# AdaLN block with gated linear recurrence and top-2 expert feed-forward

A Trainium2 kernel in Tile, and a series of changes to it. Each change is traced through the code, then its result is given.

The kernel runs eight 512-token blocks, four per batch. Each is normalised on VectorE, transposed on TensorE, modulated into an `hw` tile on ScalarE, gated, and scanned by `tensor_tensor_scan` in `recur`, each scan after a batch's first starting from the previous block's last column. Router logits then pick two experts per token; GPSIMD scatters token rows into the DRAM tensor `xs`, and `items` fetches 128-row tiles, runs each through its expert and scatters the result into `ys`, which `finish` sums. Until `last_root`, calls through `V`, `G`, `S` and `M` are pinned to program order by `tc.keep_in_program_order`. Semaphores follow from tracked tile accesses, and each pool tag has a fixed number of slots, freed when a tile's last accessor is done.

## The inputs

The reference program's inputs, by name, type and shape:

~~~text
L0_attn_x: float32 [2, 2048, 128]
L0_attn_a_param: float32 [128]
L0_attn_w_in: float32 [8, 16, 16]
L0_attn_w_a: float32 [8, 16, 16]
L0_ffn_rw1: float32 [128, 512]
L0_ffn_rb1: float32 [512]
L0_ffn_rw2: float32 [512, 8]
L0_ffn_rb2: float32 [8]
L0_ffn_w1: float32 [8, 128, 512]
L0_ffn_b1: float32 [8, 512]
L0_ffn_w2: float32 [8, 512, 128]
L0_ffn_b2: float32 [8, 128]
L0_c: float32 [2, 128]
L0_wmod: float32 [128, 768]
~~~

## The kernel

This version passes the check below.

~~~python
from contextlib import ExitStack
import concourse.bass as bass
import concourse.tile as tile
from concourse import mybir
from concourse.bass import ds, ts
from concourse.masks import make_identity
from concourse._compat import with_exitstack
F32 = mybir.dt.float32
BF16 = mybir.dt.bfloat16
I32 = mybir.dt.int32
AF = mybir.ActivationFunctionType
ALU = mybir.AluOpType
AX = mybir.AxisListType
PSUM = bass.MemoryType.PSUM
DRAM = bass.MemoryType.DRAM
ENG = mybir.EngineType
P = 128
TB = 512
NS = TB // P
EPS = 1e-5
C_SCAN = 8.0
F32_MAX = 3.4028234e38
TOPK = 2
MAGIC = 0x5F3759DF
ROW = 132
@with_exitstack
def adaln_block_kernel(
    ctx: ExitStack,
    tc: tile.TileContext,
    x: bass.AP,
    head: bass.AP,
    wmod: bass.AP,
    rw1: bass.AP,
    tail: bass.AP,
    w1: bass.AP,
    w2: bass.AP,
    out: bass.AP,
):
    nc = tc.nc
    B, T, D = x.shape
    E, HC = w2.shape[1:3]
    HID = HC * P
    BS = (head.shape[1] - B - 1) // 2
    NH = D // BS
    N = B * T
    NB = N // TB
    BPB = T // TB
    NT = N // P
    NCH = 2 * B
    CT = NT // NCH
    BPC = NB // NCH
    R = N + P
    END = E * R
    assert D == P and T % TB == 0 and HID % P == 0 and B == 2
    def tiles_of(tokens, whole):
        rows_ = TOPK * tokens
        return -(-(rows_ - E * (P - 1)) // P) if whole else (rows_ + E * (P - 1)) // P
    HAVE = [tiles_of((c + 1) * CT * P, c + 1 < NCH) for c in range(NCH)]
    LIST = [h - l for l, h in zip([0] + HAVE, HAVE)]
    NF = tiles_of(N - CT * P, False)
    xf = x.flatten_outer_dims().rearrange("(t p) d -> p t d", p=P)
    outf = out.flatten_outer_dims().rearrange("(t p) d -> p t d", p=P)
    const = ctx.enter_context(tc.tile_pool(name="const", bufs=1))
    tok = ctx.enter_context(tc.tile_pool(name="tok", bufs=1))
    small = ctx.enter_context(tc.tile_pool(name="small", bufs=2))
    work = ctx.enter_context(tc.tile_pool(name="work", bufs=2))
    rec = ctx.enter_context(tc.tile_pool(name="rec", bufs=5))
    ffn = ctx.enter_context(tc.tile_pool(name="ffn", bufs=3))
    dram = ctx.enter_context(tc.tile_pool(name="dram", bufs=1, space=DRAM))
    p_h = ctx.enter_context(tc.tile_pool(name="p_h", bufs=4, space=PSUM))
    p_o = ctx.enter_context(tc.tile_pool(name="p_o", bufs=2, space=PSUM))
    p_t = ctx.enter_context(tc.tile_pool(name="p_t", bufs=2, space=PSUM))
    head_sb = const.tile([P, B + 1 + 2 * BS], F32, name="head_sb")
    nc.sync.dma_start(head_sb, head)
    cond_sb, ap_sb = head_sb[:, :B], head_sb[:, B : B + 1]
    wg = head_sb[:, B + 1 :].rearrange("p (j e) -> p j e", j=2)
    x_sb = tok.tile([P, NT, D], F32, name="x_sb")
    wmod_sb = ffn.tile([P, NS, TOPK, D], F32, tag="yl", name="wmod_sb", bufs=2)
    wmod_sb = wmod_sb.rearrange("p s k d -> p (s k d)")[:, : 6 * D]
    for blk in range(NB):
        nc.sync.dma_start(x_sb[:, ts(blk, NS), :], xf[:, ts(blk, NS), :])
        if blk == 0:
            nc.sync.dma_start(wmod_sb, wmod)
    rw1_sb = const.tile([P, HID], F32, name="rw1_sb")
    nc.sync.dma_start(rw1_sb, rw1)
    tail_sb = const.tile([P, HC + HC * E + E], F32, name="tail_sb")
    nc.sync.dma_start(tail_sb, tail)
    rb1_sb = tail_sb[:, :HC]
    rb2_sb = tail_sb[:, HC + HC * E :]
    rw2_sb = const.tile([P, HC, 32], F32, name="rw2_sb")
    nc.gpsimd.memset(rw2_sb, 0.0)
    nc.gpsimd.tensor_copy(
        rw2_sb[:, :, :E], tail_sb[:, HC : HC + HC * E].rearrange("p (c e) -> p c e", c=HC)
    )
    WC = HID + HC + D
    wc_sb = const.tile([P, E, WC], F32, name="wc_sb")
    nc.sync.dma_start(wc_sb, w1)
    w2_sb = const.tile([P, E, HC, D], F32, name="w2_sb")
    nc.sync.dma_start(w2_sb, w2)
    ident = const.tile([P, P], F32, name="ident")
    make_identity(nc, ident)
    mask = const.tile([P, NH, BS], F32, name="mask")
    nc.gpsimd.memset(mask, 1.0)
    nc.gpsimd.affine_select(
        out=mask, in_=mask, pattern=[[-BS, NH], [0, BS]], compare_op=ALU.is_ge,
        fill=0.0, base=0, channel_multiplier=1,
    )
    nc.gpsimd.affine_select(
        out=mask, in_=mask, pattern=[[BS, NH], [0, BS]], compare_op=ALU.is_ge,
        fill=0.0, base=BS - 1, channel_multiplier=-1,
    )
    def iota_f(name, shape, pattern, base, mult):
        t = const.tile(shape, F32, name=name)
        nc.gpsimd.iota(
            t, pattern=pattern, base=base, channel_multiplier=mult,
            allow_small_or_imprecise_dtypes=True,
        )
        return t
    NLM = -(-max(LIST) // 4) * 4
    eidx = iota_f("eidx", [P, E], [[1, E]], -E, 0)
    ebase = iota_f("ebase", [P, E], [[R, E]], 0, 0)
    iidx = iota_f("iidx", [1, NLM], [[1, NLM]], 0, 0)
    irow = iota_f("irow", [1, NLM], [[P, NLM]], 0, 0)
    didx = const.tile([P, NT, TOPK], I32, name="didx")
    nc.gpsimd.iota(
        didx, pattern=[[TOPK * P, NT], [1, TOPK]], base=0, channel_multiplier=TOPK
    )
    scratch = const.tile([P, 1], F32, name="scratch")
    tiny = const.tile([P, 1], F32, name="tiny")
    nc.vector.memset(tiny, 1e-30)
    mhalf = const.tile([P, 1], F32, name="mhalf")
    nc.vector.memset(mhalf, -0.5)
    ones_f = const.tile([P, P], F32, name="ones_f")
    nc.vector.memset(ones_f, 1.0)
    ones_b = const.tile([P, P], BF16, name="ones_b")
    nc.vector.memset(ones_b, 1.0)
    after = const.tile([P, P], BF16, name="after")
    nc.gpsimd.memset(after, -1.0)
    nc.gpsimd.affine_select(
        out=after, in_=after, pattern=[[-1, P]], compare_op=ALU.is_ge,
        fill=0.0, base=0, channel_multiplier=1,
    )
    carry = const.tile([P, E, CT], F32, name="carry")
    nc.vector.memset(carry, 1.0)
    nc.vector.memset(carry[:, :, 0:1], 0.0)
    pad = const.tile([P, ROW], F32, name="pad")
    nc.gpsimd.memset(pad, 0.0)
    nowhere = const.tile([P, 1], I32, name="nowhere")
    nc.gpsimd.iota(nowhere, pattern=[[0, 1]], base=TOPK * N, channel_multiplier=0)
    nc.gpsimd.tensor_copy(pad[:, D : D + 1].bitcast(I32), nowhere)
    wbd = const.tile([P, 2, NH, BS], F32, name="wbd")
    for j in range(2):
        nc.gpsimd.tensor_tensor(
            wbd[:, j], mask, wg[:, j, :].unsqueeze(1).to_broadcast([P, NH, BS]), ALU.mult
        )
    class Pinned:
        def __init__(self, engine):
            self.engine = engine
        def __getattr__(self, name):
            f = getattr(self.engine, name)
            return lambda *args, **kw: tc.keep_in_program_order(f(*args, **kw))
    V, G, S, M = (Pinned(e) for e in (nc.vector, nc.gpsimd, nc.scalar, nc.tensor))
    act = S.activation
    def weave(*chains):
        chains = list(chains)
        while chains:
            for ch in list(chains):
                if next(ch, ch) is ch:
                    chains.remove(ch)
    def run(chain):
        for _ in chain:
            pass
    SA, CA, GA, SB, CB, GB = range(6)
    act(scratch, tiny, AF.Exp)
    sc = const.tile([P, B], F32, name="sc")
    act(sc, cond_sb, AF.Tanh, scale=0.5)
    mod = const.tile([P, 6, B], F32, name="mod")
    hga = const.tile([P, B], F32, name="hga")
    pm = p_t.tile([P, 6, B], F32, tag="pt", name="pm")
    G.tensor_scalar(sc, sc, 0.5, 0.5, ALU.mult, ALU.add)
    G.tensor_tensor(sc, sc, cond_sb, ALU.mult)
    for j in range(6):
        M.matmul(pm[:, j, :], wmod_sb[:, ts(j, D)], sc, start=True, stop=True)
    def modulation():
        S.copy(mod, pm)
        for j in (CA, CB):
            G.tensor_scalar(mod[:, j, :], mod[:, j, :], 1.0, 1.0, ALU.mult, ALU.add)
    def last_gates():
        for j in (GA, GB):
            sgn = small.tile([P, B], F32, tag="sgn", name=f"sgn_{j}")
            yield V.tensor_scalar(sgn, mod[:, j, :], 0.0, 2.0, ALU.is_ge, ALU.mult)
            mag = small.tile([P, B], F32, tag="mag", name=f"mag_{j}")
            yield V.scalar_tensor_tensor(
                mag, mod[:, j, :], -1.0, mod[:, j, :], ALU.mult, ALU.max
            )
            yield V.tensor_scalar_max(mag, mag, 0.25)
            yield V.scalar_tensor_tensor(mod[:, j, :], sgn, -1.0, mag, ALU.add, ALU.mult)
            if j == GA:
                yield V.tensor_scalar_mul(hga, mod[:, GA, :], 0.5)
    gbb = const.tile([P, B, D], F32, name="gbb")
    def spread():
        for b in range(B):
            dg = small.tile([P, P], F32, tag="dg", name=f"dg_{b}")
            nc.vector.tensor_scalar_mul(dg, ident, mod[:, GB, b : b + 1])
            pg = p_t.tile([P, D], F32, tag="pt", name="pg")
            nc.tensor.matmul(pg, ones_f, dg, start=True, stop=True)
            nc.scalar.copy(gbb[:, b, :], pg)
    rate = const.tile([P, 3], F32, name="rate")
    u = small.tile([P, 1], F32, tag="u", name="u")
    V.scalar_tensor_tensor(u, ap_sb, -1.0, ap_sb, ALU.mult, ALU.max)
    act(u, u, AF.Exp, scale=-1.0)
    def rates():
        z = small.tile([P, 1], F32, tag="z", name="z")
        yield V.tensor_scalar_add(z, u, 2.0)
        yield V.reciprocal(z, z)
        yield V.tensor_mul(z, z, u)
        z2 = small.tile([P, 1], F32, tag="z2", name="z2")
        yield V.tensor_mul(z2, z, z)
        poly = small.tile([P, 1], F32, tag="poly", name="poly")
        yield V.tensor_scalar(poly, z2, 1.0 / 15, 1.0 / 13, ALU.mult, ALU.add)
        for k in (11, 9, 7, 5, 3, 1):
            yield V.tensor_scalar(poly, poly, z2, 1.0 / k, ALU.mult, ALU.add)
        yield V.tensor_mul(poly, poly, z)
        yield V.tensor_scalar_mul(poly, poly, 2.0)
        yield V.scalar_tensor_tensor(poly, ap_sb, 0.0, poly, ALU.max, ALU.add)
        yield V.tensor_scalar_mul(rate[:, 0:1], poly, -C_SCAN / 2)
        yield V.tensor_scalar_mul(rate[:, 1:2], poly, C_SCAN / 4)
        yield V.tensor_scalar_add(rate[:, 2:3], rate[:, 1:2], 1e-30)
    rows = [
        tok.tile([P, CT, TOPK, ROW], F32, name=f"rows_{c}") for c in range(NCH)
    ]
    xs = dram.tile([END + P, ROW], F32, name="xs")
    ys = dram.tile([TOPK * N, D], F32, name="ys")
    def apart(ins, *groups, joins=None):
        for group in groups:
            tc.declare_no_dep(ins.ins, group=group, reason="distinct rows")
        if joins is not None:
            tc.add_to_no_dep_group(joins, ins.ins)
    def xs_groups(lo):
        return [f"xs{c}" for c in range(lo, NCH + 1)]
    written = [[] for _ in range(NCH + 1)]
    def behind(ins, others):
        for other in others:
            tc.add_manual_dep(
                ins.ins, other.ins.name,
                mybir.DependencyInfo(mybir.DependencyClass.Sync, mybir.DependencyReason.DATA),
                reason="rows of a tile",
            )
    for c in range(NCH):
        for k in range(TOPK):
            nc.gpsimd.tensor_copy(
                rows[c][:, :, k, D].bitcast(I32), didx[:, ts(c, CT), k]
            )
            nc.gpsimd.memset(rows[c][:, :, k, D + 2 :], 0.0)
    written[NCH].append(nc.sync.dma_start(xs[END:, :], pad))
    apart(written[NCH][-1], joins=f"xs{NCH}")
    mv1 = tok.tile([P, NT, 2], F32, name="mv1")
    rstd1 = tok.tile([P, NT], F32, name="rstd1")
    nmr1 = tok.tile([P, NT], F32, name="nmr1")
    mv2 = tok.tile([P, NT, 2], F32, name="mv2")
    rstd2 = tok.tile([P, NT], F32, name="rstd2")
    def stats(src, mv):
        sts = [small.tile([P, 6], F32, tag="bnst", name="bnst", bufs=8) for _ in range(NS)]
        for s in range(NS):
            yield V.bn_stats(sts[s], src[:, s, :])
        for s in range(NS):
            yield V.bn_aggr(mv[:, s, :], sts[s])
    def inv_std(mv, rstd):
        n = mv.shape[1]
        def tmp(tag):
            return small.tile([P, n], F32, tag=f"{tag}{n}", name=tag)
        v, y, t, w = tmp("nv"), tmp("ny"), tmp("nt"), tmp("nw")
        yield V.tensor_scalar_add(v, mv[:, :, 1], EPS)
        yi = y.bitcast(I32)
        yield V.tensor_single_scalar(yi, v.bitcast(I32), 1, ALU.arith_shift_right)
        yield V.tensor_scalar(yi, yi, -1.0, float(MAGIC), ALU.mult, ALU.add)
        yield V.tensor_mul(t, y, y)
        yield V.scalar_tensor_tensor(t, t, -0.5, v, ALU.mult, ALU.mult)
        yield V.scalar_tensor_tensor(y, t, 1.5, y, ALU.add, ALU.mult)
        yield V.tensor_mul(t, y, y)
        yield V.tensor_mul(w, t, v)
        yield V.tensor_scalar(t, w, 0.375, -1.25, ALU.mult, ALU.add)
        yield V.tensor_mul(t, t, w)
        yield V.scalar_tensor_tensor(rstd, t, 1.875, y, ALU.add, ALU.mult)
    def inv_std_g(mv, rstd):
        n = mv.shape[1]
        v = small.tile([P, n], F32, tag=f"gv{n}", name="gv")
        G.tensor_scalar(v, mv[:, :, 1], 1.0, EPS, ALU.mult, ALU.add)
        G.tensor_tensor(rstd, v, mhalf.to_broadcast([P, n]), ALU.pow)
    def evac_mod(dst, pt, b, js, jc):
        return act(
            dst, pt, AF.Identity, bias=mod[:, js, b : b + 1], scale=mod[:, jc, b : b + 1]
        )
    hw, ga, tau, ta, txs, pxa = {}, {}, {}, {}, {}, {}
    def stats_in(b, k):
        blk = b * BPB + k
        return stats(x_sb[:, ts(blk, NS), :], mv1[:, ts(blk, NS), :])
    def root_in(b, ks):
        sl = slice((b * BPB + ks[0]) * NS, (b * BPB + ks[-1] + 1) * NS)
        return (inv_std_g if b == 0 else inv_std)(mv1[:, sl, :], rstd1[:, sl])
    xns = {}
    def norm_in(b, k, eng):
        if eng is G:
            sl = ts(b * BPB + k, NS)
            G.tensor_tensor(nmr1[:, sl], mv1[:, sl, 0], rstd1[:, sl], ALU.mult)
            G.tensor_scalar(nmr1[:, sl], nmr1[:, sl], -1.0, 0.0, ALU.mult, ALU.add)
        xns[b, k] = xn = work.tile([P, NS, D], F32, tag="xn", name="xn", bufs=4)
        for s in range(NS):
            t = (b * BPB + k) * NS + s
            if eng is V:
                yield V.tensor_scalar(
                    xn[:, s, :], x_sb[:, t, :], mv1[:, t, 0:1], rstd1[:, t : t + 1],
                    ALU.subtract, ALU.mult,
                )
            else:
                yield G.tensor_scalar(
                    xn[:, s, :], x_sb[:, t, :], rstd1[:, t : t + 1], nmr1[:, t : t + 1],
                    ALU.mult, ALU.add,
                )
    def enter(b, k):
        pt = p_t.tile([P, TB], F32, tag="pt", name="pt_n")
        xn = xns.pop((b, k))
        for s in range(NS):
            M.transpose(pt[:, ts(s, P)], xn[:, s, :], ident)
        hw[b, k] = rec.tile([P, TB], F32, tag="hw", name="hw", bufs=7)
        evac_mod(hw[b, k], pt, b, SA, CA)
    def gates(b, k):
        px = p_h.tile([P, TB], F32, tag="ph", name="px")
        M.matmul(
            px, wbd[:, 0].rearrange("p h e -> p (h e)"), hw[b, k], start=True, stop=True
        )
        pa = p_h.tile([P, TB], F32, tag="ph", name="pa")
        M.matmul(
            pa, wbd[:, 1].rearrange("p h e -> p (h e)"), hw[b, k], start=True, stop=True
        )
        pxa[b, k] = px, pa
    def tanhs(b, k):
        px, pa = pxa.pop((b, k))
        tx = work.tile([P, TB], F32, tag="tx", name="tx")
        act(tx, px, AF.Tanh, scale=0.5)
        ta[b, k] = work.tile([P, TB], F32, tag="ta", name="ta")
        act(ta[b, k], pa, AF.Tanh, scale=0.5)
        txs[b, k] = tx
    def gated(b, k):
        g, tx = hga[:, b : b + 1], txs.pop((b, k))
        G.tensor_scalar(tx, tx, g, g, ALU.mult, ALU.add)
        G.tensor_tensor(hw[b, k], tx, hw[b, k], ALU.mult)
    def decay(b, k):
        ga[b, k] = rec.tile([P, TB], F32, tag="ga", name="ga")
        act(ga[b, k], ta[b, k], AF.Exp, bias=rate[:, 0:1], scale=rate[:, 0:1])
        tau[b, k] = rec.tile([P, TB], F32, tag="tau", name="tau")
        act(tau[b, k], ta[b, k], AF.Tanh, bias=rate[:, 2:3], scale=rate[:, 1:2])
    def drive(b, k):
        V.scalar_tensor_tensor(hw[b, k], ga[b, k], 1.0, hw[b, k], ALU.add, ALU.mult)
    def root(b, k):
        return act(tau[b, k], tau[b, k], AF.Sqrt)
    ends, pys = {}, {}
    def recur(b, k):
        yield V.tensor_mul(hw[b, k], hw[b, k], tau[b, k])
        y = work.tile([P, TB], F32, tag="y", name="y")
        yield V.tensor_tensor_scan(
            y, ga[b, k], hw[b, k],
            0.0 if k == 0 else ends[b][:, TB - 1 : TB], ALU.mult, ALU.add,
        )
        ends[b] = y
        pys[b, k] = p_o.tile([P, NS, D], F32, tag="po", name="pt_y")
        for s in range(NS):
            M.transpose(pys[b, k][:, s, :], y[:, ts(s, P)], ident)
    h2, prs = {}, {}
    def stats_out(b, k):
        blk = b * BPB + k
        x2 = x_sb[:, ts(blk, NS), :]
        yield V.tensor_add(x2, x2, pys.pop((b, k)))
        yield from stats(x2, mv2[:, ts(blk, NS), :])
    def root_out(b, k):
        blk = b * BPB + k
        f = inv_std_g if b == 0 else inv_std
        return f(mv2[:, ts(blk, NS), :], rstd2[:, ts(blk, NS)])
    def norm_out(b, k):
        pt = prs[b, k] = p_t.tile([P, TB], F32, tag="pt", name="pt_r")
        for s in range(NS):
            t = (b * BPB + k) * NS + s
            xn = work.tile([P, D], F32, tag="xn2", name="xn2", bufs=6)
            yield V.tensor_scalar(
                xn, x_sb[:, t, :], mv2[:, t, 0:1], rstd2[:, t : t + 1],
                ALU.subtract, ALU.mult,
            )
            M.transpose(pt[:, ts(s, P)], xn, ident)
    def modulate(b, k):
        h2[b, k] = work.tile([P, TB], F32, tag="h2", name="h2", bufs=4)
        evac_mod(h2[b, k], prs.pop((b, k)), b, SB, CB)
    logits = tok.tile([P, NT, E], F32, name="logits")
    def route(b, k):
        blk = b * BPB + k
        pl = p_o.tile([P, P], F32, tag="po", name="pl")
        for c in range(HC):
            ph = p_h.tile([P, TB], F32, tag="ph", name="ph_r")
            nc.tensor.matmul(ph, rw1_sb[:, ts(c, P)], h2[b, k], start=True, stop=True)
            r = ffn.tile([P, TB], F32, tag="r", name="r", bufs=4)
            act(r, ph, AF.Silu, bias=rb1_sb[:, c : c + 1])
            for s in range(NS):
                nc.tensor.matmul(
                    pl[ts(s, 32), :], rw2_sb[:, c, :], r[:, ts(s, P)],
                    start=(c == 0), stop=(c == HC - 1),
                )
        pt = p_t.tile([P, NS, D], F32, tag="pt", name="pt_b")
        for s in range(NS):
            nc.tensor.transpose(pt[:, s, :], h2[b, k][:, ts(s, P)], ident)
        rw = rows[blk // BPC][:, ts(blk % BPC, NS), :, :D]
        nc.scalar.copy(rw, pt.unsqueeze(2).to_broadcast([P, NS, TOPK, D]))
        lT = ffn.tile([P, P], F32, tag="lT", name="lT", bufs=2)
        nc.scalar.copy(lT, pl)
        pt = p_t.tile([P, NS, 32], F32, tag="pt", name="pt_l")
        nc.tensor.transpose(pt.rearrange("p s e -> p (s e)"), lT, ident)
        nc.vector.tensor_tensor(
            logits[:, ts(blk, NS), :], pt[:, :, :E],
            rb2_sb.unsqueeze(1).to_broadcast([P, NS, E]), ALU.add,
        )
    nexts = [ebase]
    def dispatch(c):
        lg = logits[:, ts(c, CT), :]
        full = [P, CT, E]
        def wide(v):
            return v.unsqueeze(2).to_broadcast(full)
        eb = eidx.unsqueeze(1).to_broadcast(full)
        def tmp(tag, shape=full, dt=F32):
            return small.tile(shape, dt, tag=tag, name=f"{tag}_{c}")
        def pick(src, k):
            m = tmp(f"m{k}", [P, CT])
            nc.vector.tensor_reduce(m, src, AX.X, ALU.max)
            eq = tmp(f"eq{k}")
            nc.vector.tensor_tensor(eq, src, wide(m), ALU.is_equal)
            nc.vector.tensor_tensor(eq, eq, eb, ALU.mult)
            first = tmp(f"first{k}", [P, CT])
            nc.vector.tensor_reduce(first, eq, AX.X, ALU.min)
            oh = tmp(f"oh{k}")
            nc.vector.tensor_tensor(oh, wide(first), eb, ALU.is_equal)
            return m, oh
        m1, oh1 = pick(lg, 1)
        rest = tmp("rest")
        nc.vector.tensor_scalar(rest, oh1, -2.0, 1.0, ALU.mult, ALU.add)
        nc.vector.scalar_tensor_tensor(rest, rest, F32_MAX, lg, ALU.mult, ALU.min)
        m2, oh2 = pick(rest, 2)
        df = tmp("df", [P, CT])
        nc.vector.tensor_sub(df, m1, m2)
        nc.scalar.activation(df, df, AF.Tanh, scale=0.5)
        ohb = tmp("ohb", [P, E, CT], BF16)
        nc.vector.tensor_tensor(ohb.rearrange("p e t -> p t e"), oh1, oh2, ALU.add)
        pc = p_t.tile([P, 2, E, CT], F32, tag="pt", name="pc")
        for j, m in enumerate((ones_b, after)):
            nc.tensor.matmul(
                pc[:, j].rearrange("p e t -> p (e t)"), m,
                ohb.rearrange("p e t -> p (e t)"), start=True, stop=True,
            )
        run = tmp("run", [P, E, CT])
        nc.vector.tensor_tensor_scan(
            run.rearrange("p e t -> p (e t)"), carry.rearrange("p e t -> p (e t)"),
            pc[:, 0].rearrange("p e t -> p (e t)"), 0.0, ALU.mult, ALU.add,
        )
        pos = tmp("pos", [P, E, CT])
        nc.vector.tensor_tensor(pos, run, pc[:, 1], ALU.add)
        nc.vector.tensor_tensor(
            pos, pos, nexts[c].unsqueeze(2).to_broadcast([P, E, CT]), ALU.add
        )
        slot = const.tile([P, TOPK, CT], I32, name=f"slot_{c}")
        for k, oh in enumerate((oh1, oh2)):
            sel = tmp(f"sel{k}")
            nc.vector.tensor_tensor(sel, oh, pos.rearrange("p e t -> p t e"), ALU.mult)
            sf = tmp(f"sf{k}", [P, CT])
            nc.vector.tensor_reduce(sf, sel, AX.X, ALU.add)
            nc.vector.tensor_copy(slot[:, k, :], sf)
            nc.vector.tensor_scalar(
                rows[c][:, :, k, D + 1], df, 0.5 - k, 0.5, ALU.mult, ALU.add
            )
        nx = const.tile([P, E], F32, name=f"next_{c + 1}")
        nc.vector.tensor_tensor(nx, nexts[c], run[:, :, CT - 1], ALU.add)
        nexts.append(nx)
        for t in range(CT):
            for k in range(TOPK):
                pending.append((c, t, k, slot))
    pending = []
    def scatter(n):
        for c, t, k, slot in pending[:n]:
            st = G.indirect_dma_start(
                out=xs[:, :],
                out_offset=bass.IndirectOffsetOnAxis(ap=slot[:, k, t : t + 1], axis=0),
                in_=rows[c][:, t, k, :], in_offset=None,
                bounds_check=END - 1, oob_is_err=False,
            )
            apart(st, *xs_groups(0), "loads", joins=f"xs{c}")
            written[c].append(st)
        del pending[:n]
    def values(ap, engines, lo, hi):
        _, v = nc.values_load_multi_w_load_instructions(
            ap, engines=engines, min_val=lo, max_val=hi,
            skip_runtime_bounds_check_because="counts are bounded by the tokens",
        )
        return v
    one = [1, E]
    def fresh(tag, shape=one, dt=F32):
        return small.tile(shape, dt, tag="list_" + tag, name="list_" + tag, bufs=1)
    def counts(c, tag):
        n = fresh(tag)
        nc.vector.tensor_sub(n, nexts[c + 1][0:1, :], ebase[0:1, :])
        return n
    def tiles(n, round_up, tag):
        ti = fresh(tag + "i", dt=I32)
        nc.vector.tensor_scalar_add(ti, n, float(P - 1) if round_up else 0.0)
        nc.vector.tensor_single_scalar(ti, ti, P.bit_length() - 1, ALU.arith_shift_right)
        t = fresh(tag)
        nc.vector.tensor_copy(t, ti)
        return t
    def listing(avail, start, n, tag):
        S = avail.shape[1]
        NL = -(-n // 4) * 4
        upto = fresh(tag + "u", [1, S])
        nc.vector.tensor_tensor_scan(upto, ones_f[0:1, :S], avail, 0.0, ALU.mult, ALU.add)
        jump = fresh(tag + "j", [1, S])
        nc.vector.tensor_sub(jump, start[:, 1:], start[:, :S])
        nc.vector.scalar_tensor_tensor(jump, avail, -float(P), jump, ALU.mult, ALU.add)
        full = [1, NL, S]
        past = fresh(tag + "p", full)
        nc.vector.tensor_tensor(
            past, upto.unsqueeze(1).to_broadcast(full),
            iidx[:, :NL].unsqueeze(2).to_broadcast(full), ALU.is_le,
        )
        seg = fresh(tag + "s", [1, NL])
        nc.vector.tensor_reduce(seg, past, AX.X, ALU.add)
        meta = fresh(tag + "m", [1, 2, NL], I32)
        ex = fresh(tag + "e", [1, NL])
        if S > E:
            nc.vector.tensor_scalar(ex, seg, float(E), -float(E), ALU.is_ge, ALU.mult)
            nc.vector.tensor_add(seg, seg, ex)
        nc.vector.tensor_scalar_min(meta[:, 1, :], seg, float(E - 1))
        nc.vector.tensor_tensor(
            past, past, jump.unsqueeze(1).to_broadcast(full), ALU.mult
        )
        nc.vector.tensor_reduce(ex, past, AX.X, ALU.add)
        nc.vector.tensor_add(ex, ex, irow[:, :NL])
        nc.vector.tensor_scalar(
            meta[:, 0, :], ex, start[:, 0:1], float(END), ALU.add, ALU.min
        )
        return meta, upto
    def starts(parts, tag):
        st = fresh(tag, [1, len(parts) * E + 1])
        nc.vector.memset(st[:, len(parts) * E :], float(END))
        for j, q in enumerate(parts):
            if q is None:
                nc.vector.tensor_copy(st[:, ts(j, E)], ebase[0:1, :])
            else:
                nc.vector.scalar_tensor_tensor(
                    st[:, ts(j, E)], q, float(P), ebase[0:1, :], ALU.mult, ALU.add
                )
        return st
    def taken(avail, upto, n, tag):
        t = fresh(tag)
        nc.vector.tensor_scalar(t, upto, -1.0, float(n), ALU.mult, ALU.add)
        nc.vector.tensor_add(t, t, avail)
        nc.vector.tensor_scalar_max(t, t, 0.0)
        nc.vector.tensor_tensor(t, t, avail, ALU.min)
        return t
    queue = []
    def enlist(c, meta, n):
        for i in range(0, n, 4):
            ri = values(meta[:, 0, i : i + 4], [ENG.SP], 0, END)
            ei = values(meta[:, 1, i : i + 4], [ENG.PE, ENG.DVE], 0, E - 1)
            for j in range(min(4, n - i)):
                queue.append((ri[j], ei[j], c))
    XG, YG = TB // ROW, TB // D
    held, xg, yg = {}, {}, {}
    def fetch(i):
        r, _, c = queue[i]
        if i % XG == 0:
            xg[0] = rec.tile([P, XG, ROW], F32, tag="ga", name="xr")
        xr = xg[0][:, i % XG, :]
        ld = nc.sync.dma_start(xr, xs[ds(r, P), :])
        apart(ld, *xs_groups(c + 1) if c + 1 < NCH else (), joins="loads")
        behind(ld, [w for ws in (written[: c + 1] if c + 1 < NCH else written) for w in ws])
        held[i] = [xr]
    def turn(i):
        xr, e = held[i][0], queue[i][1]
        wc = ffn.tile([P, WC], F32, tag="wc", name="wc", bufs=4)
        nc.vector.tensor_copy(wc, wc_sb[:, ds(e, 1), :].rearrange("p o w -> p (o w)"))
        pt = p_t.tile([P, P], F32, tag="pt", name="pt_i")
        nc.tensor.transpose(pt, xr[:, :D], ident)
        xT = ffn.tile([P, P], F32, tag="xT", name="xT", bufs=3)
        nc.scalar.copy(xT, pt)
        held[i] += [wc, xT]
    def hidden(i):
        _, wc, xT = held[i]
        ph = p_h.tile([P, HC, P], F32, tag="ph", name="ph")
        g = ffn.tile([P, TB], F32, tag="r", name="g", bufs=4)
        g = g.rearrange("p (c t) -> p c t", c=HC)
        for c in range(HC):
            nc.tensor.matmul(ph[:, c, :], wc[:, ts(c, P)], xT, start=True, stop=True)
        for c in range(HC):
            nc.scalar.activation(
                g[:, c, :], ph[:, c, :], AF.Silu, bias=wc[:, HID + c : HID + c + 1]
            )
        held[i] += [g]
    def output(i):
        e = queue[i][1]
        xr, wc, _, g = held.pop(i)
        po = p_o.tile([P, D], F32, tag="po", name="po")
        for c in range(HC):
            nc.tensor.matmul(
                po, g[:, c, :], w2_sb[:, ds(e, 1), c, :].rearrange("p o d -> p (o d)"),
                start=(c == 0), stop=(c == HC - 1),
            )
        if i % YG == 0:
            yg[0] = rec.tile([P, YG, D], F32, tag="tau", name="yi")
        y = yg[0][:, i % YG, :]
        nc.vector.tensor_tensor(y, po, wc[:, HID + HC :], ALU.add)
        nc.vector.tensor_scalar_mul(y, y, xr[:, D + 1 : D + 2])
        st = G.indirect_dma_start(
            out=ys[:, :],
            out_offset=bass.IndirectOffsetOnAxis(ap=xr[:, D : D + 1].bitcast(I32), axis=0),
            in_=y, in_offset=None, bounds_check=TOPK * N - 1, oob_is_err=False,
        )
        apart(st, "ysa", "ysb", "sums", joins="ysa" if i < NF else "ysb")
    AHEAD = 8
    todo = {"fetch": 0, "turn": 0, "hidden": 0, "output": 0}
    def items(n):
        for _ in range(n):
            i = todo["output"]
            while todo["fetch"] < min(i + AHEAD, len(queue)):
                fetch(todo["fetch"])
                todo["fetch"] += 1
            while todo["turn"] < min(i + 3, len(queue)):
                turn(todo["turn"])
                todo["turn"] += 1
            while todo["hidden"] < min(i + 2, len(queue)):
                hidden(todo["hidden"])
                todo["hidden"] += 1
            output(i)
            todo["output"] += 1
            scatter(1)
    yf = ys.rearrange("(t p k) d -> p t k d", p=P, k=TOPK)
    def finish(blk):
        yl = ffn.tile([P, NS, TOPK, D], F32, tag="yl", name="yl", bufs=2)
        ld = nc.sync.dma_start(yl, yf[:, ts(blk, NS)])
        tc.add_to_no_dep_group("sums", ld.ins)
        o = yl[:, :, 0, :]
        nc.vector.tensor_tensor(o, o, yl[:, :, 1, :], ALU.add)
        nc.vector.tensor_tensor(
            o, o, gbb[:, blk // BPB, :].unsqueeze(1).to_broadcast([P, NS, D]), ALU.mult
        )
        nc.vector.tensor_tensor(o, o, x_sb[:, ts(blk, NS), :], ALU.add)
        nc.sync.dma_start(outf[:, ts(blk, NS), :], o)
    used = None
    def whole_tiles(c):
        nonlocal used
        av = tiles(counts(c, f"n{c}"), False, f"av{c}")
        if used is not None:
            nc.vector.tensor_sub(av, av, used)
        meta, upto = listing(av, starts([used], f"st{c}"), LIST[c], f"l{c}")
        q = taken(av, upto, LIST[c], f"q{c}")
        if used is not None:
            nc.vector.tensor_add(q, q, used)
        used = q
        enlist(c, meta, LIST[c])
    def all_tiles():
        rowp = fresh("rowp", one, I32)
        nc.vector.tensor_copy(rowp, nexts[NCH][0:1, :])
        for e in range(E):
            r = values(rowp[:, e : e + 1], [ENG.SP], 0, END - P)[0]
            pd = nc.sync.dma_start(xs[ds(r, P), :], pad)
            apart(pd, *xs_groups(0), "loads", joins=f"xs{NCH}")
            written[NCH].append(pd)
        f0 = tiles(counts(NCH - 2, "nf"), True, "f0")
        nc.vector.tensor_tensor(f0, f0, used, ALU.max)
        f3 = tiles(counts(NCH - 1, "nl"), True, "f3")
        av = fresh("av", [1, 2 * E])
        nc.vector.tensor_sub(av[:, :E], f0, used)
        nc.vector.tensor_sub(av[:, E:], f3, f0)
        meta, _ = listing(av, starts([used, f0], "st"), LIST[-1], "l")
        enlist(NCH - 1, meta, LIST[-1])
    K = range(BPB)
    run(stats_in(0, 0))
    root_in(0, [0])
    weave(stats_in(0, 1), rates())
    root_in(0, [1])
    run(norm_in(0, 0, V))
    modulation()
    enter(0, 0)
    run(stats_in(0, 2))
    root_in(0, [2])
    run(norm_in(0, 1, V))
    gates(0, 0)
    enter(0, 1)
    weave(last_gates(), stats_in(0, 3))
    root_in(0, [3])
    run(norm_in(0, 2, V))
    tanhs(0, 0)
    gates(0, 1)
    enter(0, 2)
    decay(0, 0)
    gated(0, 0)
    run(norm_in(0, 3, V))
    tanhs(0, 1)
    gates(0, 2)
    enter(0, 3)
    decay(0, 1)
    gated(0, 1)
    weave(stats_in(1, 0), stats_in(1, 1))
    drive(0, 0)
    weave(stats_in(1, 2), stats_in(1, 3))
    drive(0, 1)
    run(root_in(1, K))
    run(norm_in(1, 0, V))
    tanhs(0, 2)
    gates(0, 3)
    enter(1, 0)
    decay(0, 2)
    gated(0, 2)
    run(norm_in(1, 1, V))
    drive(0, 2)
    tanhs(0, 3)
    gates(1, 0)
    enter(1, 1)
    decay(0, 3)
    gated(0, 3)
    run(norm_in(1, 2, V))
    drive(0, 3)
    for k in K:
        root(0, k)
    run(norm_in(1, 3, V))
    run(recur(0, 0))
    run(recur(0, 1))
    tanhs(1, 0)
    gates(1, 1)
    enter(1, 2)
    decay(1, 0)
    gated(1, 0)
    run(stats_out(0, 0))
    root_out(0, 0)
    run(stats_out(0, 1))
    root_out(0, 1)
    run(norm_out(0, 0))
    run(recur(0, 2))
    tanhs(1, 1)
    gates(1, 2)
    modulate(0, 0)
    enter(1, 3)
    decay(1, 1)
    gated(1, 1)
    run(stats_out(0, 2))
    run(norm_out(0, 1))
    root_out(0, 2)
    run(recur(0, 3))
    tanhs(1, 2)
    gates(1, 3)
    modulate(0, 1)
    decay(1, 2)
    gated(1, 2)
    drive(1, 0)
    run(stats_out(0, 3))
    root_out(0, 3)
    run(norm_out(0, 2))
    tanhs(1, 3)
    decay(1, 3)
    gated(1, 3)
    modulate(0, 2)
    drive(1, 1)
    drive(1, 2)
    run(norm_out(0, 3))
    drive(1, 3)
    for k in K:
        last_root = root(1, k)
    M = nc.tensor
    act = nc.scalar.activation
    V = nc.vector
    with tc.issue_after(last_root.ins):
        modulate(0, 3)
        run(recur(1, 0))
        run(recur(1, 1))
        run(stats_out(1, 0))
        route(0, 0)
        route(0, 1)
        dispatch(0)
        scatter(2 * NT)
        weave(root_out(1, 0), stats_out(1, 1))
        run(norm_out(1, 0))
        modulate(1, 0)
        route(0, 2)
        run(recur(1, 2))
        weave(root_out(1, 1), stats_out(1, 2))
        run(norm_out(1, 1))
        modulate(1, 1)
        route(0, 3)
        dispatch(1)
        scatter(2 * NT)
        whole_tiles(0)
        run(recur(1, 3))
        weave(root_out(1, 2), stats_out(1, 3))
        run(norm_out(1, 2))
        modulate(1, 2)
        route(1, 0)
        run(root_out(1, 3))
        run(norm_out(1, 3))
        modulate(1, 3)
        route(1, 1)
        dispatch(2)
        whole_tiles(1)
        spread()
        route(1, 2)
        route(1, 3)
        dispatch(3)
        whole_tiles(2)
        items(HAVE[2] - 3)
        all_tiles()
        items(NF - HAVE[2] + 3)
        for blk in range((NCH - 1) * BPC):
            finish(blk)
        items(HAVE[-1] - NF)
        for blk in range((NCH - 1) * BPC, NB):
            finish(blk)
def kernel(**inputs):
    import numpy as np
    import concourse.bacc as bacc
    from concourse.bass_utils import run_bass_kernel_spmd
    g = {k: np.asarray(v) for k, v in inputs.items()}
    x = g["L0_attn_x"]
    D = x.shape[2]
    w2 = g["L0_ffn_w2"]
    E, HID, _ = w2.shape
    HC = HID // P
    lay = {
        "x": x,
        "head": np.concatenate(
            [
                g["L0_c"].T, g["L0_attn_a_param"].reshape(D, 1),
                g["L0_attn_w_in"].reshape(D, -1), g["L0_attn_w_a"].reshape(D, -1),
            ], axis=1,
        ),
        "wmod": g["L0_wmod"],
        "rw1": g["L0_ffn_rw1"],
        "tail": np.concatenate(
            [
                g["L0_ffn_rb1"].reshape(HC, P).T,
                g["L0_ffn_rw2"].reshape(HC, P, E).transpose(1, 0, 2).reshape(P, HC * E),
                np.broadcast_to(g["L0_ffn_rb2"], (P, E)),
            ], axis=1,
        ),
        "w1": np.concatenate(
            [
                g["L0_ffn_w1"].transpose(1, 0, 2),
                g["L0_ffn_b1"].reshape(E, HC, P).transpose(2, 0, 1),
                np.broadcast_to(g["L0_ffn_b2"], (P, E, D)),
            ], axis=2,
        ),
        "w2": w2.reshape(E, HC, P, D).transpose(2, 0, 1, 3),
    }
    nc = bacc.Bacc("TRN2", target_bir_lowering=False, num_devices=1)
    arrays, args = {}, []
    for name, a in lay.items():
        a = np.ascontiguousarray(a)
        arrays[f"in_{name}"] = a
        args.append(
            nc.dram_tensor(f"in_{name}", a.shape, mybir.dt.from_np(a.dtype), kind="ExternalInput").ap()
        )
    args.append(nc.dram_tensor("out_0", x.shape, F32, kind="ExternalOutput").ap())
    with tile.TileContext(nc) as tc:
        adaln_block_kernel(tc, *args)
    r = run_bass_kernel_spmd(nc, [arrays], core_ids=[0])
    return r.results[0]["out_0"]
~~~

## The check

Each version is built for the chip and then run in the instruction-level simulator with its race detector on. The run must end, and the outputs must be finite and agree with the reference within bounds. A version can fail by a data race (a PSUM bank conflict among them), a semaphore race, a deadlock, NaN or inf, wrong values, a read of memory that it has not written, or a refusal by the build. The simulator fills memory that was never written with NaN and refuses most reads of bytes that still belong to an earlier tile. Tile gives a tile its slot at its first write; tiles of one tag take their slots in the order in which the code first writes them, while other ready work may be reordered; a deadlock over slots is found when the kernel is built.

## Change 1, to the kernel above

~~~diff
--- before.py
+++ after.py
@@ -7,6 +7,7 @@
 from concourse._compat import with_exitstack
 F32 = mybir.dt.float32
 BF16 = mybir.dt.bfloat16
+F32R = mybir.dt.float32r
 I32 = mybir.dt.int32
 AF = mybir.ActivationFunctionType
 ALU = mybir.AluOpType
@@ -21,6 +22,7 @@
 C_SCAN = 8.0
 F32_MAX = 3.4028234e38
 TOPK = 2
+WARM = 8
 MAGIC = 0x5F3759DF
 ROW = 132
 @with_exitstack
@@ -177,6 +179,9 @@
     mod = const.tile([P, 6, B], F32, name="mod")
     hga = const.tile([P, B], F32, name="hga")
     pm = p_t.tile([P, 6, B], F32, tag="pt", name="pm")
+    for _ in range(WARM):
+        pw = p_h.tile([P, P], F32, tag="ph", name="pw")
+        M.matmul(pw, ones_f, ones_f, start=True, stop=True)
     G.tensor_scalar(sc, sc, 0.5, 0.5, ALU.mult, ALU.add)
     G.tensor_tensor(sc, sc, cond_sb, ALU.mult)
     for j in range(6):
@@ -226,9 +231,10 @@
         yield V.tensor_scalar_mul(rate[:, 0:1], poly, -C_SCAN / 2)
         yield V.tensor_scalar_mul(rate[:, 1:2], poly, C_SCAN / 4)
         yield V.tensor_scalar_add(rate[:, 2:3], rate[:, 1:2], 1e-30)
-    rows = [
-        tok.tile([P, CT, TOPK, ROW], F32, name=f"rows_{c}") for c in range(NCH)
-    ]
+    rows = [tok.tile([P, CT, TOPK, ROW], F32, name=f"rows_{c}") for c in range(2)]
+    for r in rows:
+        nc.gpsimd.memset(r[:, :, :, D:], 0.0)
+    rows = rows * (NCH // 2)
     xs = dram.tile([END + P, ROW], F32, name="xs")
     ys = dram.tile([TOPK * N, D], F32, name="ys")
     def apart(ins, *groups, joins=None):
@@ -246,12 +252,6 @@
                 mybir.DependencyInfo(mybir.DependencyClass.Sync, mybir.DependencyReason.DATA),
                 reason="rows of a tile",
             )
-    for c in range(NCH):
-        for k in range(TOPK):
-            nc.gpsimd.tensor_copy(
-                rows[c][:, :, k, D].bitcast(I32), didx[:, ts(c, CT), k]
-            )
-            nc.gpsimd.memset(rows[c][:, :, k, D + 2 :], 0.0)
     written[NCH].append(nc.sync.dma_start(xs[END:, :], pad))
     apart(written[NCH][-1], joins=f"xs{NCH}")
     mv1 = tok.tile([P, NT, 2], F32, name="mv1")
@@ -304,7 +304,7 @@
             sl = ts(b * BPB + k, NS)
             G.tensor_tensor(nmr1[:, sl], mv1[:, sl, 0], rstd1[:, sl], ALU.mult)
             G.tensor_scalar(nmr1[:, sl], nmr1[:, sl], -1.0, 0.0, ALU.mult, ALU.add)
-        xns[b, k] = xn = work.tile([P, NS, D], F32, tag="xn", name="xn", bufs=4)
+        xns[b, k] = xn = work.tile([P, NS, D], F32, tag="xn", name="xn", bufs=3)
         for s in range(NS):
             t = (b * BPB + k) * NS + s
             if eng is V:
@@ -469,6 +469,7 @@
             sf = tmp(f"sf{k}", [P, CT])
             nc.vector.tensor_reduce(sf, sel, AX.X, ALU.add)
             nc.vector.tensor_copy(slot[:, k, :], sf)
+            nc.vector.tensor_copy(rows[c][:, :, k, D].bitcast(I32), didx[:, ts(c, CT), k])
             nc.vector.tensor_scalar(
                 rows[c][:, :, k, D + 1], df, 0.5 - k, 0.5, ALU.mult, ALU.add
             )
@@ -676,93 +677,84 @@
         meta, _ = listing(av, starts([used, f0], "st"), LIST[-1], "l")
         enlist(NCH - 1, meta, LIST[-1])
     K = range(BPB)
+    def inner(b, k):
+        tanhs(b, k)
+        decay(b, k)
+        gated(b, k)
+    r = rates()
     run(stats_in(0, 0))
     root_in(0, [0])
-    weave(stats_in(0, 1), rates())
-    root_in(0, [1])
+    for _ in range(5):
+        next(r)
     run(norm_in(0, 0, V))
     modulation()
     enter(0, 0)
+    weave(stats_in(0, 1), r)
+    root_in(0, [1])
     run(stats_in(0, 2))
     root_in(0, [2])
+    gates(0, 0)
     run(norm_in(0, 1, V))
-    gates(0, 0)
     enter(0, 1)
     weave(last_gates(), stats_in(0, 3))
     root_in(0, [3])
+    inner(0, 0)
+    gates(0, 1)
     run(norm_in(0, 2, V))
-    tanhs(0, 0)
-    gates(0, 1)
     enter(0, 2)
-    decay(0, 0)
-    gated(0, 0)
+    weave(stats_in(1, 0), stats_in(1, 1))
+    inner(0, 1)
+    gates(0, 2)
     run(norm_in(0, 3, V))
-    tanhs(0, 1)
-    gates(0, 2)
     enter(0, 3)
-    decay(0, 1)
-    gated(0, 1)
-    weave(stats_in(1, 0), stats_in(1, 1))
     drive(0, 0)
     weave(stats_in(1, 2), stats_in(1, 3))
+    run(root_in(1, K))
+    inner(0, 2)
+    gates(0, 3)
+    run(norm_in(1, 0, V))
+    enter(1, 0)
     drive(0, 1)
-    run(root_in(1, K))
-    run(norm_in(1, 0, V))
-    tanhs(0, 2)
-    gates(0, 3)
-    enter(1, 0)
-    decay(0, 2)
-    gated(0, 2)
+    inner(0, 3)
+    gates(1, 0)
     run(norm_in(1, 1, V))
+    enter(1, 1)
     drive(0, 2)
-    tanhs(0, 3)
-    gates(1, 0)
-    enter(1, 1)
-    decay(0, 3)
-    gated(0, 3)
-    run(norm_in(1, 2, V))
     drive(0, 3)
     for k in K:
         root(0, k)
-    run(norm_in(1, 3, V))
+    gates(1, 1)
     run(recur(0, 0))
-    run(recur(0, 1))
-    tanhs(1, 0)
-    gates(1, 1)
-    enter(1, 2)
-    decay(1, 0)
-    gated(1, 0)
+    run(norm_in(1, 2, V))
     run(stats_out(0, 0))
     root_out(0, 0)
+    inner(1, 0)
+    enter(1, 2)
+    run(recur(0, 1))
+    run(norm_in(1, 3, V))
+    run(norm_out(0, 0))
     run(stats_out(0, 1))
     root_out(0, 1)
-    run(norm_out(0, 0))
+    inner(1, 1)
+    gates(1, 2)
+    enter(1, 3)
+    drive(1, 0)
     run(recur(0, 2))
-    tanhs(1, 1)
-    gates(1, 2)
+    run(norm_out(0, 1))
     modulate(0, 0)
-    enter(1, 3)
-    decay(1, 1)
-    gated(1, 1)
     run(stats_out(0, 2))
-    run(norm_out(0, 1))
     root_out(0, 2)
+    inner(1, 2)
+    gates(1, 3)
+    drive(1, 1)
     run(recur(0, 3))
-    tanhs(1, 2)
-    gates(1, 3)
+    run(norm_out(0, 2))
     modulate(0, 1)
-    decay(1, 2)
-    gated(1, 2)
-    drive(1, 0)
     run(stats_out(0, 3))
     root_out(0, 3)
-    run(norm_out(0, 2))
-    tanhs(1, 3)
-    decay(1, 3)
-    gated(1, 3)
+    inner(1, 3)
+    drive(1, 2)
     modulate(0, 2)
-    drive(1, 1)
-    drive(1, 2)
     run(norm_out(0, 3))
     drive(1, 3)
     for k in K:
~~~

The change adds warm-up matmuls, reorders the front-end schedule through a new `inner`, cuts tag `xn` to three slots, and lets four chunks share two `rows` tiles, with the index column written in `dispatch`. Two things are to be checked: whether each shared `rows` tile is rewritten only after the earlier chunk's scatters have read it, and whether the new order frees every `hw`, `xn` and `p_h` slot in time.

`rows * (NCH // 2)` with NCH = 4 makes `rows[2]` the tile of `rows[0]` and `rows[3]` that of `rows[1]`. `dispatch(0)` queues CT × TOPK = 16 scatters, and `scatter(2 * NT)` issues all 16 before `route(1, 0)`; those of `dispatch(1)` likewise stand before `route(1, 2)`. The ScalarE copy in `route` and the VectorE column writes in `dispatch` therefore carry a tracked wait on those reads. `apart` lifts edges only among the DMAs of its groups. Columns D and D+1 are rewritten per chunk, and the columns from D+2 on keep their zeros.

Eight `hw` tiles meet seven slots. Only `enter(1, 3)` has to reuse one, after `recur(0, 0)`, whose `root(0, 0)` precedes that `evac_mod` on ScalarE. Each `norm_in` from the fourth on takes an `xn` slot whose tile was already transposed by an earlier `enter`. Each `pw` is touched by its own matmul alone. `gates` takes two of four `ph` slots, and each pair from the third on follows the `tanhs` that read the pair two before it. All these releases, and those of tags `ga`, `tau`, `pt` and `po`, precede their waiters in code order, so pinning closes no circle.

Verdict: it passes the check.

Result: the version passed the check.

## Change 2, on top of change 1

~~~diff
--- before.py
+++ after.py
@@ -304,7 +304,7 @@
             sl = ts(b * BPB + k, NS)
             G.tensor_tensor(nmr1[:, sl], mv1[:, sl, 0], rstd1[:, sl], ALU.mult)
             G.tensor_scalar(nmr1[:, sl], nmr1[:, sl], -1.0, 0.0, ALU.mult, ALU.add)
-        xns[b, k] = xn = work.tile([P, NS, D], F32, tag="xn", name="xn", bufs=3)
+        xns[b, k] = xn = work.tile([P, NS, D], F32, tag="xn", name="xn", bufs=4)
         for s in range(NS):
             t = (b * BPB + k) * NS + s
             if eng is V:
@@ -322,7 +322,7 @@
         xn = xns.pop((b, k))
         for s in range(NS):
             M.transpose(pt[:, ts(s, P)], xn[:, s, :], ident)
-        hw[b, k] = rec.tile([P, TB], F32, tag="hw", name="hw", bufs=7)
+        hw[b, k] = rec.tile([P, TB], F32, tag="hw", name="hw")
         evac_mod(hw[b, k], pt, b, SA, CA)
     def gates(b, k):
         px = p_h.tile([P, TB], F32, tag="ph", name="px")
~~~

The change raises tag `xn` from three slots to four and lowers tag `hw` from seven slots to the `rec` pool's default of five. Two things are to be checked: whether the `hw` slot that `enter(1, 1)` writes is released by work that does not sit behind its own `evac_mod` in program order, and whether the pools still fit in SBUF with the fourth `xn` slot.

`evac_mod` makes the first write of each `hw` tile, so slots are taken in the order of the `enter` calls. Blocks (0, 0) to (0, 3) and (1, 0) fill all five, and `enter(1, 1)` asks for a sixth. The oldest tile, of block (0, 0), is last read by the scan in `recur(0, 0)`, which follows `V.tensor_mul(hw[b, k], hw[b, k], tau[b, k])`. That multiply reads the `tau` that `root(0, 0)` rewrites with `AF.Sqrt`.

Both `evac_mod` and `root` go through `act`, which is `S.activation`, pinned to ScalarE's program order. There the order is `inner(0, 3)`, `enter(1, 1)`, then the four `root(0, k)`. So the sixth `evac_mod` waits for a slot, the slot for the scan, the scan for `root(0, 0)`, and `root(0, 0)` stands behind that same `evac_mod`. No slot of five is free, and the circle is closed.

An `xn` tile is NS × D × 4 = 2048 bytes per partition, so its fourth slot adds 2048, while two fewer `hw` tiles return 4096. The pools fit, and the slot circle alone stops the build.

Verdict: it deadlocks.

Result: the version deadlocked.

~~~text
DeadlockException: Deadlock detected!
Tile hw_489 (needed by I-490, InstActivation from kernel.py::163) is waiting for a slot of tag 'hw' (without tag= or offset=, a tile's tag is its name) of pool 'rec' (bufs=5); all of that tag's slots are held by hw_234, hw_292, hw_346, hw_396, hw_462.
If the tiles on a line above must be live at the same time, raise bufs= for their tag or give some of them another tag.
  line 855, in kernel: with tile.TileContext(nc) as tc:
~~~

## Change 3, to the kernel above

~~~diff
--- before.py
+++ after.py
@@ -322,7 +322,7 @@
         xn = xns.pop((b, k))
         for s in range(NS):
             M.transpose(pt[:, ts(s, P)], xn[:, s, :], ident)
-        hw[b, k] = rec.tile([P, TB], F32, tag="hw", name="hw", bufs=7)
+        hw[b, k] = rec.tile([P, TB], F32, tag="hw", name="hw")
         evac_mod(hw[b, k], pt, b, SA, CA)
     def gates(b, k):
         px = p_h.tile([P, TB], F32, tag="ph", name="px")
~~~

The change lowers tag `hw` from seven slots to the `rec` pool's default of five. Two things are to be checked: whether the `recur` that releases the slot for `enter(1, 1)` can run without any instruction pinned after that call's `evac_mod`, and whether every later `hw` tile of batch 1 likewise gets its slot from a tile whose last reader can already run.

Slots of tag `hw` are taken at `evac_mod`, in the order (0, 0), (0, 1), (0, 2), (0, 3), (1, 0). Those five fill the tag, and `enter(1, 1)` needs a sixth. The last access to `hw` of block (0, 0) is the `V.tensor_tensor_scan` in `recur(0, 0)`, preceded by a `V.tensor_mul` with `tau` of that block. `root(0, 0)` must first take the square root of that `tau` in place.

`root` and `evac_mod` are both calls of `act`, that is `S.activation`, which keeps ScalarE's program order. The code writes `enter(1, 1)`, then `decay(0, 3)`, then the loop of `root(0, k)`. Hence `evac_mod` of (1, 1) waits for the scan, the scan for the multiply, the multiply for `root(0, 0)`, and `root(0, 0)` for `evac_mod` of (1, 1), with none of five slots free.

The later tiles, (1, 2) and (1, 3), would take the slots that `recur(0, 1)` and `recur(0, 2)` release, and both of those calls precede the matching `enter`. They add no circle, but the schedule never gets past the sixth tile, so the build ends in a deadlock.

Verdict: it deadlocks.

Result: the version deadlocked.

~~~text
DeadlockException: Deadlock detected!
Tile hw_484 (needed by I-485, InstActivation from kernel.py::161) is waiting for a slot of tag 'hw' (without tag= or offset=, a tile's tag is its name) of pool 'rec' (bufs=5); all of that tag's slots are held by hw_261, hw_292, hw_340, hw_366, hw_457.
If the tiles on a line above must be live at the same time, raise bufs= for their tag or give some of them another tag.
  line 863, in kernel: with tile.TileContext(nc) as tc:
~~~
